# A change to a kernel

A Trainium2 kernel in raw Bass for eight cores. Each change is traced through the code before it is run; then its result is given, and at the end why.

## The inputs

From the reference program:

~~~python
kernel_name = 'mk_conv_preact_d4_conv_nhwc256_r4_4f69e1'
~~~

The reference program's inputs, by name, type and shape, before any split over the cores:

~~~text
x: float32 [2, 64, 64, 64]
L0_conv_kernel: float32 [3, 3, 2, 32, 64]
L0_conv_bias: float32 [64]
L1_conv_W: float32 [64, 64]
L2_conv_W: float32 [64, 64]
L3_conv_W_in: float32 [256, 64]
L3_conv_conv_w: float32 [128, 1, 4]
L3_conv_conv_b: float32 [128]
L3_conv_W_out: float32 [64, 128]
~~~

## The kernel

This version passes the check below. Parts that the changes do not touch are left out, as marked.

~~~python
from contextlib import ExitStack
import concourse.bass as bass
from concourse import mybir
F32 = mybir.dt.float32
F16 = mybir.dt.float16
U32 = mybir.dt.uint32
ALU = mybir.AluOpType
ACT = mybir.ActivationFunctionType
CORES = 8
B, IMG, C = 2, 64, 64
SHARES = CORES // B
T = IMG * IMG
HALVES = 2
HC = HALVES * C
HT = T // HALVES
HROWS = IMG // HALVES
QT = T // SHARES
SEAMS = SHARES
CTX = C // 2
LAYERS = 2
BANK = 512
CHUNKS = HT // BANK
TILES = T // 128
HTILES = HT // 128
DI = 128
TAPS = 4
# ... lines 27 to 33 left out
STEP_TILES = 4
GROUPS = T // BANK
PCOLS = STEP_TILES * BANK
COLUMNS = 2
def blocks_in_order():
    order = []
    for g in range(0, GROUPS, COLUMNS):
        own = range(g, g + COLUMNS)
# ... lines 42 to 46 left out
BLOCKS = blocks_in_order()
STEPS = len(BLOCKS)
TURNED = [step for step, (a, g) in enumerate(BLOCKS) if a != g]
AHEAD = 3
TURN_LAG = 2
R_SLOTS, P_SLOTS, H_SLOTS, TURN_SLOTS = 2, 4, 3, 4
PAIRS = (0, 2)
Y_BANKS, Z_BANKS = (4, 5), (6, 7)
PARTIALS = [(g, a) for g in range(0, GROUPS, COLUMNS) for a in range(g + COLUMNS, GROUPS)]
# ... lines 56 to 59 left out
def partial_of(step):
    a, g = BLOCKS[step]
    first = g - g % COLUMNS
    return PARTIALS.index((first, a)) if a >= first + COLUMNS else None
def sum_order():
    order = []
    for step in range(STEPS + TURN_LAG):
        if is_turned(step - TURN_LAG):
            a, g = BLOCKS[step - TURN_LAG]
            n = partial_of(step - TURN_LAG)
            order.append(("turned", step - TURN_LAG, ("y", a) if n is None else ("z", n)))
        if step < STEPS:
            order.append(("direct", step, ("y", BLOCKS[step][1])))
    return order
SUMS = sum_order()
FIRST_SUM = {to: (kind, step) for kind, step, to in reversed(SUMS)}
LAST_SUM = {to: (kind, step) for kind, step, to in SUMS}
EMPTIED = [[] for _ in range(STEPS)]
# ... lines 78 to 83 stand in the diff
CROSSED = 2
NORMED = (slice(0, BANK), slice(BANK, 2 * BANK), slice(2 * BANK, HT))
SPREAD_BANKS = (4, 5)
VBATCH = 4
VALUE_BATCHES = HTILES // VBATCH
ROWS = BANK // IMG
LEAD = TAPS
STRIP_ROWS = HROWS + 2
TAP_ROWS = {0: 0, 2: CTX, 1: 2 * CTX}
CENTRE_ROW = 3 * CTX
NORM_PACK = 4
# ... lines 95 to 107 stand in the diff
    return 0 if n == 0 else n * ROWS + 2, (n + 1) * ROWS + 2
STRIP_INNER = slice(1, IMG - 1)
STRIP_EDGES = (
    (slice(TAP_ROWS[0], TAP_ROWS[0] + CTX), slice(IMG - 1, IMG)),
    (slice(TAP_ROWS[2], TAP_ROWS[2] + CTX), slice(0, 1)),
    (slice(TAP_ROWS[1], CENTRE_ROW + CTX), slice(0, IMG, IMG - 1)),
)
class Chain:
    def __init__(self, eng, sem):
        self.eng, self.sem, self.n = eng, sem, 0
    def link(self, ins):
        self.n += 1
        ins.then_inc(self.sem, 1)
        self.eng.wait_ge(self.sem, self.n)
def build(nc, x, x_strips, constants, conv_k, conv_b, w1, w2, w_in, dw_w, dw_b, w_out, out):
    with ExitStack() as ctx:
        def sb(name, shape, dt=F32):
            return ctx.enter_context(nc.sbuf_tensor(name, shape, dt))
        def sem(name):
            return ctx.enter_context(nc.semaphore(name))
        X = sb("X", [HC, HT])
        Xn = sb("Xn", [HC, HT])
        Hn, Hsq = sb("Hn", [HC, HT]), sb("Hsq", [HC, HT])
        XS = sb("XS", [128, T], F16)
        XR = sb("XR", [128, T], F16)
        TS = sb("TS", [128, HALVES, HTILES, 2 * C], F16)
        consts = sb("consts", [128, sum(CONST_WIDTHS)])
        starts = [sum(CONST_WIDTHS[:i]) for i in range(len(CONST_WIDTHS))]
        ident, quad_mean, strip_mean, tile_rows, mask = (
            consts[:, a:a + n] for a, n in zip(starts, CONST_WIDTHS))
        ones = sb("ones", [128, 128])
        conv_w = sb("conv_w", [128, 3, C])
        conv_seam = sb("conv_seam", [128, 2, SEAMS, C])
        conv_bias = sb("conv_bias", [HC, 1])
# ... lines 142 to 144 left out
        w_scaled = sb("w_scaled", [HC, LAYERS, HC])
        y_unscale = sb("y_unscale", [HC, LAYERS])
        w_in_nat = sb("w_in_nat", [DI, 2, C])
        w_out_nat = sb("w_out_nat", [C, DI])
        dw = sb("dw", [DI, TAPS])
        dw_bias = sb("dw_bias", [DI, 1])
        w_taps_nat = sb("w_taps_nat", [DI, TAPS, C])
        w_taps = sb("w_taps", [128, 2, DI])
        gate_abs = sb("gate_abs", [DI, C])
        gate_max = sb("gate_max", [DI, 1])
        gate_pow = sb("gate_pow", [DI, 1])
        gate_inv = sb("gate_inv", [DI, 1])
        gate_unscale = sb("gate_unscale", [DI, 1])
        gate_nat = sb("gate_nat", [DI, C])
        gate_t = sb("gate_t", [C, DI])
# ... lines 160 to 166 stand in the diff
        eps, unread = sb("eps", [HC, 1]), sb("unread", [HC, 1])
        gvar = sb("gvar", [HC, 1])
        gstd = sb("gstd", [HC, 1])
        rstd0 = sb("rstd0", [HC, 1])
        newton = sb("newton", [HC, 1])
        rhalf = sb("rhalf", [HC, 1])
        mhalf = sb("mhalf", [HC, 1])
        rstd = sb("rstd", [HC, 1])
        nshift = sb("nshift", [HC, 1])
        row_of = sb("row_of", [128, HTILES, HC])
        n2, nrm, nrt, inv = (sb(n, [128, 128]) for n in ("n2", "nrm", "nrt", "inv"))
        TW = sb("TW", [128, HALVES, HTILES, C])
        Rr = [sb(f"R{i}", [128, PCOLS])[:] for i in range(R_SLOTS)]
        turned_parts = sb("turned_parts", [128, 2 * TURN_SLOTS, PCOLS], F16)
        Th, Tl = ([turned_parts[:, 2 * i + part, :] for i in range(TURN_SLOTS)] for part in range(2))
        Pp = [sb(f"P{i}", [128, PCOLS])[:] for i in range(P_SLOTS)]
        Ph = [sb(f"Ph{i}", [128, PCOLS], F16)[:] for i in range(H_SLOTS)]
        Pl = [sb(f"Pl{i}", [128, PCOLS], F16)[:] for i in range(H_SLOTS)]
        strips = turned_parts[:].rearrange("p s n -> p (s n)")[:, 0:2 * HALVES * STRIP_ROWS * IMG].bitcast(F32).rearrange(
# ... lines 186 to 192 stand in the diff
        Yg = [Hsq[:, own_piece(n)] for n in range(OWN)]
        PS = ctx.enter_context(nc.psum_tensor("PS", [128, 8, BANK], F32))
        def value_sums(v):
            return PS[:, v, :].rearrange("p (k h d) -> p h k d", h=HALVES, d=C)
        consts_loaded, conv_w_loaded, sim_w_loaded, ssm_w_loaded = (
            sem(n) for n in ("consts_loaded", "conv_w_loaded", "sim_w_loaded", "ssm_w_loaded"))
        x_loaded = [sem(f"x_loaded{n}") for n in range(CHUNKS)]
        strip_loaded = [sem(f"strip_loaded{n}") for n in range(CHUNKS)]
        row_of_zeroed, rows_of_ready = sem("row_of_zeroed"), sem("rows_of_ready")
        ones_ready, zeros_ready, seam_w_ready = sem("ones_ready"), sem("zeros_ready"), sem("seam_w_ready")
        dve_step, epi_step = sem("dve_step"), sem("epi_step")
        wsq_ready, wnorm_ready, wstd_in, wstd_ready, wscaled_ready = (
            sem(n) for n in ("wsq_ready", "wnorm_ready", "wstd_in", "wstd_ready", "wscaled_ready"))
        wgate_ready, gate_lo_ready = sem("wgate_ready"), sem("gate_lo_ready")
        wtaps_ready, wtapsT_ready, w_last_ready = sem("wtaps_ready"), sem("wtapsT_ready"), sem("w_last_ready")
        stats_ready, gmean_ready, dev2_ready, gvar_ready, std_ready, norm_ready = (
            sem(n) for n in ("stats_ready", "gmean_ready", "dev2_ready", "gvar_ready", "std_ready", "norm_ready"))
        strip_dve_ready, strip_act_ready, conv_ready, x_updated = (
            sem(n) for n in ("strip_dve_ready", "strip_act_ready", "conv_ready", "x_updated"))
        h_ready, hsq_ready, hsq_last_ready, n2_ready, n2max_ready, nrm_ready, inv_ready = (
            sem(n) for n in ("h_ready", "hsq_ready", "hsq_last_ready", "n2_ready", "n2max_ready", "nrm_ready", "inv_ready"))
        bc_ready, xn_ready = sem("bc_ready"), sem("xn_ready")
        hi_ready = [sem(f"hi{h}_ready") for h in range(HALVES)]
        lo_ready = [sem(f"lo{h}_ready") for h in range(HALVES)]
        hi_crossed, lo_crossed = sem("hi_crossed"), sem("lo_crossed")
        moved1 = [sem(f"moved1_{i}") for i in range(CHUNKS)]
        t_ready, thi_ready, tlo_ready = sem("t_ready"), sem("thi_ready"), sem("tlo_ready")
# ... lines 220 to 243 stand in the diff
        ZEROS = 5
        CONV_LOADS = 7
        block = ctx.enter_context(nc.Block())
        @block.sync
        def _(sp):
            for n in range(CHUNKS):
                sp.dma_start(X[:, chunk(n)], x[:, chunk(n)]).then_inc(x_loaded[n], 16)
            sp.dma_start(consts[:], constants).then_inc(consts_loaded, 16)
            for n in range(CHUNKS):
                first, end = strip_part(n)
                sp.dma_start(strips[:, :, first:end, :], x_strips[:, :, first:end, :]).then_inc(strip_loaded[n], 16)
                if n == 0:
                    for kx in (0, 2):
                        sp.dma_start(conv_w[TAP_ROWS[kx]:TAP_ROWS[kx] + CTX, :, :],
                                     conv_k[:, kx, 0].rearrange("k c f -> c k f")).then_inc(conv_w_loaded, 16)
                    for ky in (0, 2):
                        sp.dma_start(conv_w[TAP_ROWS[1]:TAP_ROWS[1] + CTX, ky, :], conv_k[ky, 1, 0]).then_inc(
                            conv_w_loaded, 16)
                    sp.dma_start(conv_w[CENTRE_ROW:, 1, :], conv_k[1, 1, 1]).then_inc(conv_w_loaded, 16)
                    for h in range(HALVES):
                        sp.dma_start(conv_bias[half_of(h), :], conv_b.rearrange("(f o) -> f o", o=1)).then_inc(
                            conv_w_loaded, 16)
                if n == 1:
                    for l, w in enumerate((w1, w2)):
                        for h in range(HALVES):
                            sp.dma_start(w_diag[half_of(h), l, half_of(h)], w).then_inc(sim_w_loaded, 16)
# ... lines 270 to 273 left out
            for layer in range(LAYERS):
                for i in range(CHUNKS):
                    cols = chunk(CHUNKS + i)
# ... lines 277 to 292 left out
            sp.wait_ge(stored, 16 * OWN)
        @block.gpsimd
        def _(pool):
# ... lines 296 to 306 left out
            for side, ky in enumerate((0, 2)):
                for k in range(SEAMS):
                    nc.gpsimd.tensor_tensor(conv_seam[:, side, k, :], conv_w[:, ky, :],
                                            mask[:, k:k + 1].to_broadcast([128, C]), ALU.mult).then_inc(seam_w_ready, 1)
            pool.wait_ge(sim_w_loaded, 16 * LAYERS * HALVES)
            nc.gpsimd.tensor_tensor(w_sq[:], w_diag[:], w_diag[:], ALU.mult).then_inc(wsq_ready, 1)
            rows = half_of(1)
            for layer in range(LAYERS):
                for i in range(CHUNKS):
                    cols, at = chunk(i), chunk(CHUNKS + i)
                    pool.wait_ge(xn_ready, layer * CHUNKS + i + 1)
                    one = ones[rows, 0:1].to_broadcast([C, BANK])
                    nc.gpsimd.tensor_tensor(XR[rows, at], Xn[rows, cols], one, ALU.mult).then_inc(hi_ready[1], 1)
# ... lines 320 to 334 stand in the diff
                act.wait_ge(gmean_ready, done)
                nc.scalar.activation(dev2[:], PS[:, 6, 0:1], ACT.Square, bias=mv[:, 0:1], scale=-1.0).then_inc(dev2_ready, 1)
                act.wait_ge(gvar_ready, done)
                nc.scalar.activation(gstd[:], PS[:, 4, 0:1], ACT.Sqrt, bias=eps[:]).then_inc(std_ready, 1)
            act.wait_ge(zeros_ready, ZEROS)
            nc.scalar.activation(unread[:], eps[:], ACT.Sqrt)
            group_std(1)
            act.wait_ge(norm_ready, 1)
            for n in range(CHUNKS):
                act.wait_ge(strip_loaded[n], 16)
                first, end = strip_part(n)
                part = strip[1][:, first:end, STRIP_INNER]
                nc.scalar.activation(part, part, ACT.Identity, bias=nshift[:], scale=rstd[:]).then_inc(strip_act_ready, 1)
            act.wait_ge(wstd_in, 1)
            nc.scalar.activation(w_pow[:], w_pow[:], ACT.Sqrt).then_inc(wstd_ready, 1)
            for layer in range(LAYERS):
# ... lines 351 to 358 left out
                act.wait_ge(norm_ready, layer + 2)
# ... lines 360 to 369 left out
                for i in range(CROSSED):
                    act.wait_ge(xn_ready, layer * CHUNKS + i + 1)
                    cols = chunk(i)
                    nc.scalar.activation(XS[0:C, cols], Xn[0:C, cols], ACT.Copy).then_inc(hi_ready[0], 1)
                    nc.scalar.activation(XR[C:HC, cols], Xn[0:C, cols], ACT.Copy).then_inc(hi_crossed, 1)
                def relu(step):
                    at = layer * STEPS + step
                    if at >= R_SLOTS:
                        act.wait_ge(sq_done, at - R_SLOTS + 1)
                    for e in range(2):
                        bank = PAIRS[(at * 2 + e) % len(PAIRS)]
# ... lines 381 to 384 left out
                def square(step):
                    at = layer * STEPS + step
# ... lines 387 to 389 left out
                    nc.scalar.activation(Pp[at % P_SLOTS], Rr[at % R_SLOTS], ACT.Square).then_inc(sq_done, 1)
# ... lines 391 to 397 left out
            act.wait_ge(norm_ready, LAYERS + 2)
            own = half_of(0)
            for n in range(OWN):
                nc.scalar.activation(seq[C:2 * C, LEAD + n * PIECE:LEAD + (n + 1) * PIECE], X[own, own_piece(n)],
                                     ACT.Identity, bias=nshift[own, :], scale=rstd[own, :]).then_inc(seq_second_ready, 1)
            for n in range(OWN):
# ... lines 404 to 408 left out
        def _(dve):
            link = Chain(dve, dve_step).link
            for h in range(HALVES):
                nc.vector.memset(w_diag[half_of(h), :, half_of(1 - h)], 0.0).then_inc(zeros_ready, 1)
            nc.vector.memset(conv_w[TAP_ROWS[1]:TAP_ROWS[1] + CTX, 1, :], 0.0).then_inc(zeros_ready, 1)
            nc.vector.memset(conv_w[CENTRE_ROW:, 0:3:2, :], 0.0).then_inc(zeros_ready, 1)
            nc.vector.memset(eps[:], GN_EPS).then_inc(zeros_ready, 1)
            for n in range(CHUNKS):
# ... lines 417 to 424 stand in the diff
                nc.vector.reciprocal(rstd0[:], gstd[:])
                link(nc.vector.tensor_scalar(gvar[:], PS[:, 4, 0:1], GN_EPS, None, ALU.add))
                nc.vector.scalar_tensor_tensor(out=newton[:], in0=rstd0[:], scalar=rstd0[:, 0:1], in1=gvar[:],
                                               op0=ALU.mult, op1=ALU.mult)
                nc.vector.tensor_scalar(rhalf[:], rstd0[:], -0.5, None, ALU.mult)
                link(nc.vector.scalar_tensor_tensor(out=mhalf[:], in0=gmean[:], scalar=0.5, in1=rstd0[:],
                                                    op0=ALU.mult, op1=ALU.mult))
                nc.vector.scalar_tensor_tensor(out=rstd[:], in0=newton[:], scalar=-3.0, in1=rhalf[:],
                                               op0=ALU.add, op1=ALU.mult)
                nc.vector.scalar_tensor_tensor(out=nshift[:], in0=newton[:], scalar=-3.0, in1=mhalf[:],
# ... lines 435 to 443 stand in the diff
                normalised(part, part, slice(0, HC))
                for rows, edge in STRIP_EDGES:
# ... lines 446 to 451 stand in the diff
                nc.vector.tensor_scalar(w_pow[:].rearrange(flat), PS[:, 4, 0:LAYERS * HC], 1e-30, None,
                                        ALU.max).then_inc(wstd_in, 1)
                dve.wait_ge(wstd_ready, 1)
                bits = w_pow[:].rearrange(flat).bitcast(U32)
                link(nc.vector.tensor_scalar(bits, bits, EXPONENT, None, ALU.bitwise_and))
                mirrored = w_sq[:].rearrange(flat).bitcast(U32)
                link(nc.vector.tensor_scalar(mirrored, bits, EXPONENT, None, ALU.bitwise_xor))
                nc.vector.scalar_tensor_tensor(out=w_scaled[:], in0=w_diag[:], scalar=T_SCALE / 2, in1=w_sq[:],
                                               op0=ALU.mult, op1=ALU.mult).then_inc(wscaled_ready, 1)
            def output_scales():
                dve.wait_ge(wscaled_ready, 1)
                for l in range(LAYERS):
                    ins = nc.vector.scalar_tensor_tensor(out=w_sq[:, l, :], in0=w_pow[:, l, :],
                                                         scalar=1.0 / (T_SCALE * P_SCALE), in1=ident,
                                                         op0=ALU.mult, op1=ALU.mult)
                link(ins)
                link(nc.vector.tensor_reduce(out=y_unscale[:], in_=w_sq[:], axis=mybir.AxisListType.X, op=ALU.add))
            def last_weights():
                dve.wait_ge(ssm_w_loaded, 16 * 4)
                for i in range(TAPS):
                    ins = nc.vector.tensor_scalar(w_taps_nat[:, i, :], w_in_nat[:, 0, :], dw[:, TAPS - 1 - i:TAPS - i], None,
                                                  ALU.mult)
                ins.then_inc(wtaps_ready, 1)
                gate = w_in_nat[:, 1, :]
                link(nc.vector.scalar_tensor_tensor(out=gate_abs[:], in0=gate, scalar=-1.0, in1=gate, op0=ALU.mult,
                                                    op1=ALU.max))
                link(nc.vector.tensor_reduce(out=gate_max[:], in_=gate_abs[:], axis=mybir.AxisListType.X, op=ALU.max))
# ... lines 479 to 482 left out
                nc.vector.tensor_scalar(gate_unscale[:], gate_pow[:], 1.0 / (T_SCALE * XN_SCALE), None, ALU.mult)
                nc.vector.tensor_scalar(gate_nat[:], gate, gate_inv[:, 0:1], T_SCALE, ALU.mult, ALU.mult).then_inc(
                    wgate_ready, 1)
            def split_gate():
                dve.wait_ge(w_last_ready, 1)
# ... lines 488 to 501 stand in the diff
            for layer in range(LAYERS):
                group_norm(layer + 2)
                dve.wait_ge(norm_ready, layer + 2)
                for cols in NORMED:
                    normalised(Hn[:, cols], X[:, cols], slice(0, HC)).then_inc(h_ready, 1)
                dve.wait_ge(h_ready, (layer + 1) * len(NORMED))
                last = chunk(CHUNKS - 1)
                nc.vector.tensor_tensor(Hsq[:, last], Hn[:, last], Hn[:, last], ALU.mult).then_inc(hsq_last_ready, 1)
# ... lines 510 to 513 left out
                link(nc.vector.scalar_tensor_tensor(out=nrt[:], in0=nrm[:], scalar=-0.5 * XN_SCALE, in1=nrm[:],
                                                    op0=ALU.mult, op1=ALU.mult))
                link(nc.vector.tensor_tensor(nrt[:], nrt[:], n2[:], ALU.mult))
                nc.vector.scalar_tensor_tensor(out=inv[:], in0=nrt[:], scalar=1.5 * XN_SCALE, in1=nrm[:],
                                               op0=ALU.add, op1=ALU.mult).then_inc(inv_ready, 1)
                def value_parts(half):
                    dve.wait_ge(tw_ready, (layer + 1) * VALUE_BATCHES)
                    nc.vector.tensor_copy(TS[:, half, :, 0:C], TW[:, half]).then_inc(thi_ready, 1)
                    dve.wait_ge(thi_ready, layer * HALVES + half + 1)
                    nc.vector.tensor_tensor(TS[:, half, :, C:2 * C], TW[:, half], TS[:, half, :, 0:C],
                                            ALU.subtract).then_inc(tlo_ready, 1)
                def unit_vectors(i):
                    dve.wait_ge(bc_ready, layer * CHUNKS + i + 1)
                    cols = chunk(i)
                    nc.vector.tensor_tensor(Xn[:, cols], PS[:, SPREAD_BANKS[i % 2], :], Hn[:, cols], ALU.mult).then_inc(
                        xn_ready, 1)
                def unit_vectors_lo(i):
                    rows, cols = half_of(0), chunk(i)
                    dve.wait_ge(hi_ready[0], layer * CHUNKS + i + 1)
                    nc.vector.tensor_tensor(XR[rows, cols], Xn[rows, cols], XS[rows, cols], ALU.subtract).then_inc(
                        lo_ready[0], 1)
                    dve.wait_ge(lo_ready[0], layer * CHUNKS + i + 1)
                    nc.vector.tensor_copy(XS[C:HC, cols], XR[rows, cols]).then_inc(lo_crossed, 1)
# ... lines 537 to 540 left out
                for i in range(CROSSED, CHUNKS):
                    unit_vectors(i)
                    rows, cols = half_of(0), chunk(i)
                    dve.wait_ge(xn_ready, layer * CHUNKS + i + 1)
                    nc.vector.tensor_copy(XS[rows, cols], Xn[rows, cols]).then_inc(hi_ready[0], 1)
                    dve.wait_ge(hi_ready[0], layer * CHUNKS + i + 1)
                    nc.vector.tensor_copy(XR[C:HC, cols], XS[rows, cols])
                    unit_vectors_lo(i)
                def part_hi(step):
                    at, n = layer * STEPS + step, nth_turned(layer, step)
# ... lines 551 to 557 stand in the diff
                    at, n = layer * STEPS + step, nth_turned(layer, step)
# ... lines 559 to 574 stand in the diff
                    wait_summed(dve, layer, ("y", group))
                    for part in range(2):
                        add_to_image(group, Y_BANKS[group % len(Y_BANKS)], y_used, part)
                def add_partial(n):
                    wait_summed(dve, layer, ("z", n))
# ... lines 580 to 586 stand in the diff
                        part_lo(step)
                    if step == 0:
                        value_parts(0)
                    if step == 4:
                        value_parts(1)
                    if (layer, step) == (0, 1):
                        output_scales()
                    if (layer, step) == (0, 16):
                        last_weights()
                    if (layer, step) == (1, 6):
# ... lines 597 to 602 stand in the diff
                            add_sums(group)
                        if group >= CHUNKS and LAST_ADDED[group] == to:
                            dve.wait_ge(x_added, added)
                            ins = statistics(group - CHUNKS)
# ... lines 607 to 617 stand in the diff
                dve.wait_ge(h_hi_ready, n + 1)
                nc.vector.scalar_tensor_tensor(out=Hs[C:2 * C, own_piece(n)], in0=tokens, scalar=XN_SCALE,
                                               in1=Hs[0:C, own_piece(n)], op0=ALU.mult, op1=ALU.subtract).then_inc(
                    h_lo_ready, 1)
            def into_image(n):
                dve.wait_ge(o_ready, n + 1)
                nc.vector.tensor_tensor(X[own, own_piece(n)], PS[0:C, 4 + n, 0:PIECE], X[own, own_piece(n)],
                                        ALU.add).then_inc(x_final, 1)
            for n in range(OWN):
                dve.wait_ge(silu_done, n + 1)
                nc.vector.scalar_tensor_tensor(out=Yg[n], in0=Su[n], scalar=4.0, in1=Sz[n],
                                               op0=ALU.mult, op1=ALU.mult).then_inc(gated_ready, 1)
# ... lines 630 to 633 left out
        def _(pe):
            mm = nc.tensor.matmul
# ... lines 636 to 638 left out
            def group_means(done, means=quad_mean):
                keep_warm(WARM_PRODUCTS[done - 1][0])
                pe.wait_ge(stats_ready, done)
                ins = mm(PS[:, 6, 0:1], quad_mean, mv[:, 0:1], start=True, stop=True)
                if means is not quad_mean:
                    ins = mm(PS[:, 6, 1:2], means, mv[:, 0:1], start=True, stop=True)
                ins.then_inc(gmean_ready, 1)
                mm(PS[:, 4, 0:1], means, mv[:, 1:2], start=True, stop=False)
                pe.wait_ge(dev2_ready, done)
                mm(PS[:, 4, 0:1], means, dev2[:], start=False, stop=True).then_inc(gvar_ready, 1)
                keep_warm(WARM_PRODUCTS[done - 1][1])
# ... lines 650 to 655 left out
            for n in range(CHUNKS):
                pe.wait_ge(strip_dve_ready, n + 1)
                pe.wait_ge(strip_act_ready, n + 1)
                seam_above = n % 2 == 0
                seam_ky, full_ky = (0, 2) if seam_above else (2, 0)
                beside = slice(0, IMG) if seam_above else slice(BANK - IMG, BANK)
                rest = slice(IMG, BANK) if seam_above else slice(0, BANK - IMG)
# ... lines 663 to 681 stand in the diff
                       stop=True).then_inc(wnorm_ready, 1)
            def transpose_last_weights():
                pe.wait_ge(wtaps_ready, 1)
                for s in range(2):
                    nc.tensor.transpose(PS[:, 3, s * DI:(s + 1) * DI],
                                        w_taps_nat[:, 2 * s:2 * s + 2, :].rearrange("d t c -> d (t c)"), ident)
# ... lines 688 to 691 left out
            for layer in range(LAYERS):
# ... lines 693 to 695 left out
                def values(v):
                    for i in range(VBATCH):
                        k = v * VBATCH + i
                        ins = mm(PS[:, v, i * HC:(i + 1) * HC],
                                 Hn[:, k * 128:(k + 1) * 128], w_scaled[:, layer, :], start=True, stop=True)
                    ins.then_inc(t_ready, 1)
                def spread(i):
                    if i >= 2:
                        pe.wait_ge(xn_ready, layer * CHUNKS + i - 1)
                    for k in range(STEP_TILES):
                        ins = mm(PS[:, SPREAD_BANKS[i % 2], k * 128:(k + 1) * 128], row_of[:, i * STEP_TILES + k, :], inv[:],
# ... lines 707 to 714 left out
                for n in range(CHUNKS):
# ... lines 716 to 719 left out
                    for k in range(n * HTILES // CHUNKS, (n + 1) * HTILES // CHUNKS):
                        at = LAST_ROW - k // NORM_PACK * HALVES
                        rows = slice(k % NORM_PACK * 32, (k % NORM_PACK + 1) * 32)
                        ins = mm(PS[rows, 7, 0:128], tile_rows[:, at:at + 32], Hsq[:, k * 128:(k + 1) * 128],
# ... lines 724 to 733 left out
                def similarities(step):
                    a, g = BLOCKS[step]
                    queries, at = chunk(g), layer * STEPS + step
# ... lines 737 to 742 left out
                    for jj in range(STEP_TILES):
                        pair = at * 2 + jj // 2
                        bank = PAIRS[pair % len(PAIRS)] + jj % 2
# ... lines 746 to 750 left out
                        keys = XS[:, j * 128:(j + 1) * 128]
                        mm(PS[:, bank, :], keys, XS[:, queries], start=True, stop=False)
                        ins = mm(PS[:, bank, :], keys, XR[:, queries], start=False, stop=True)
                        if jj % 2 == 1:
                            ins.then_inc(s_ready, 1)
                def values_of(group, tile):
                    return divmod(group * STEP_TILES + tile, HTILES)
                def wait_bank(kind, step, to):
                    if FIRST_SUM[to] != (kind, step):
                        return
                    if to[0] == "z":
                        n = layer * len(PARTIALS) + to[1]
                        if n >= len(Z_BANKS):
                            pe.wait_ge(z_used, n - len(Z_BANKS) + 1)
                    else:
                        n = layer * GROUPS + to[1]
                        if n >= len(Y_BANKS):
                            pe.wait_ge(y_used, n - len(Y_BANKS) + 1)
                def weighted_sums(step):
                    a, g = BLOCKS[step]
                    n, to = nth_turned(layer, step), ("y", g)
                    pe.wait_ge(pl_ready, n + 1)
                    pe.wait_ge(tlo_ready, layer * HALVES + a // CHUNKS + 1)
                    wait_bank("direct", step, to)
                    first, last = FIRST_SUM[to] == ("direct", step), LAST_SUM[to] == ("direct", step)
                    for jj in range(STEP_TILES):
                        half, tile = values_of(a, jj)
                        for part in (Ph, Pl):
                            ins = mm(PS[:, Y_BANKS[g % len(Y_BANKS)], :], TS[:, half, tile, :],
                                     part[n % H_SLOTS][:, jj * BANK:(jj + 1) * BANK],
                                     start=(first and jj == 0 and part is Ph),
                                     stop=(last and jj == STEP_TILES - 1 and part is Pl))
                    ins.then_inc(pv_done, 1)
                def whole_weighted_sums(step):
                    a, g = BLOCKS[step]
                    at, to = layer * STEPS + step, ("y", g)
                    pe.wait_ge(sq_done, at + 1)
                    if step == 0:
# ... lines 789 to 815 stand in the diff
                        similarities(similar)
                    if is_turned(step - TURN_LAG):
                        turned_sums(step - TURN_LAG)
                    if step < STEPS:
                        if is_turned(step):
# ... lines 821 to 823 left out
                pe.wait_ge(z_used, (layer + 1) * len(PARTIALS))
            group_means(LAYERS + 2)
            pe.wait_ge(w_last_ready, 1)
            pe.wait_ge(gate_lo_ready, 2)
            pe.wait_ge(before_ready, 2)
            def out_product(n):
                pe.wait_ge(gated_ready, n + 1)
                mm(PS[0:C, 4 + n, 0:PIECE], w_outT[:], Yg[n], start=True, stop=True).then_inc(o_ready, 1)
            for n in range(OWN):
                pe.wait_ge(seq_first_ready, n + 1)
                pe.wait_ge(seq_second_ready, n + 1)
                at = LEAD - 1 + n * PIECE
# ... lines 836 to 838 left out
                pe.wait_ge(h_lo_ready, n + 1)
                mm(PS[:, n, PIECE:2 * PIECE], gate_hi[:], Hs[:, own_piece(n)], start=True, stop=False)
                mm(PS[:, n, PIECE:2 * PIECE], gate_lo[:], Hs[:, own_piece(n)], start=False, stop=True).then_inc(uz_ready, 1)
# ... lines 842 to 845 left out
_WEIGHTS = ['L0_conv_kernel', 'L0_conv_bias', 'L1_conv_W', 'L2_conv_W', 'L3_conv_W_in', 'L3_conv_conv_w',
            'L3_conv_conv_b', 'L3_conv_W_out']
def kernel(**inputs):
# ... lines 849 to 854 left out
    weights = {f"in_{name}_dram": _np.ascontiguousarray(inputs[name]) for name in _WEIGHTS}
# ... lines 856 to 861 left out
    for core in range(CORES):
        b, q = divmod(core, SHARES)
        turned = _np.roll(x[b], -q * turn, axis=0)
        rows = turned.reshape(HALVES, HT, C).transpose(0, 2, 1).reshape(HC, HT)
# ... lines 866 to 884 left out
~~~

## The check

Each version is built for the chip and then run in the instruction-level simulator with its race detector on. The run must end, and the outputs must be finite and agree with the reference within bounds. A version can fail by a data race, a semaphore race, a deadlock, NaN or inf, wrong values, a read of memory that it has not written, or a refusal by the build. The simulator fills memory that was never written with NaN and refuses most reads of bytes that still belong to an earlier tile. The race detector takes semaphore waits and drains, with what follows from them, as order. Queue order serves between TensorE's matmuls and transposes, except in the row-tile case below; on another engine it does not order a compute instruction's write after an earlier compute instruction's read, whatever the distance. It also counts as data races, when nothing orders them, two engines on one PSUM bank and 32-partition quadrant, reads included; two matmuls from different row tiles of one tiling mode into one bank and quadrant; and two Pool instructions in which different Q7 cores both read or both write the same 16 partitions, the cores being counted from each operand's start partition. A wait on an engine's compute instruction covers its earlier compute instructions. Most reads of SBUF or PSUM bytes last written under another tensor's name are refused, padding included.

## Change 1, to the kernel above

~~~diff
--- before.py
+++ after.py
@@ -78,6 +78,8 @@
 for kind, step, to in SUMS:
     if LAST_SUM[to] == (kind, step):
         EMPTIED[min(step + (TURN_LAG if kind == "turned" else 0) + 1, STEPS - 1)].append(to)
+def y_bank(group, within):
+    return Z_BANKS[0] if group == GROUPS - 1 and within.start else Y_BANKS[group % len(Y_BANKS)]
 def group_of(to):
     return PARTIALS[to[1]][1] if to[0] == "z" else to[1]
 LAST_ADDED = {group_of(to): to for added in EMPTIED for to in added}
@@ -95,13 +97,21 @@
 LAST_ROW = (HTILES // NORM_PACK - 1) * HALVES
 CONST_WIDTHS = (128, HC, 128, LAST_ROW + 32, SEAMS)
 START_WARM = 13
-WARM_PRODUCTS = ((0, 11), (10, 3), (6, 8), (10, 12))
+STRIPS_FIRST = 2
+WARM_PRODUCTS = ((0, 7), (10, 3), (6, 8), (10, 12))
 OWN = 4
 PIECE = QT // OWN
 def half_of(h):
     return slice(h * C, (h + 1) * C)
 def chunk(n):
     return slice(n * BANK, (n + 1) * BANK)
+SHARED_COLS = [chunk(n) for n in range(CHUNKS - 1)] + [
+    slice(HT - BANK, HT - BANK // 2), slice(HT - BANK // 2, HT)]
+LAST_HALVES = 2
+WITHIN_HALVES = (slice(0, BANK // 2), slice(BANK // 2, BANK))
+SPARE_BANK = 5
+def conv_bank(n, within):
+    return SPARE_BANK if n == CHUNKS - 1 and within.start >= BANK // 2 else n
 def own_piece(n):
     return slice(n * PIECE, (n + 1) * PIECE)
 def strip_part(n):
@@ -160,7 +170,7 @@
         gate_hi = sb("gate_hi", [2 * C, DI], F16)
         gate_lo = sb("gate_lo", [2 * C, DI], F16)
         w_outT = sb("w_outT", [DI, C])
-        bn = sb("bn", [HC, CHUNKS, 6])
+        bn = sb("bn", [HC, len(SHARED_COLS), 6])
         mv = sb("mv", [HC, 2])
         gmean = sb("gmean", [HC, 1])
         dev2 = sb("dev2", [HC, 1])
@@ -186,7 +196,6 @@
             "p (h r w) -> p h r w", h=HALVES, w=IMG)
         strip = [strips[:, h] for h in range(HALVES)]
         seq = sb("seq", [2 * C, LEAD + QT])
-        before = sb("before", [HC, TAPS - 1])
         Hs = sb("Hs", [2 * C, QT], F16)
         Su = [Xn[:, own_piece(n)] for n in range(OWN)]
         Sz = [Xn[:, own_piece(OWN + n)] for n in range(OWN)]
@@ -220,24 +229,30 @@
         s_ready, relu_done, sq_done, ph_done, pl_ready, pv_done, turned_used, x_added, y_used, z_used, tw_ready = (
             sem(n) for n in ("s_ready", "relu_done", "sq_done", "ph_done", "pl_ready", "pv_done", "turned_used", "x_added",
                              "y_used", "z_used", "tw_ready"))
+        last_half_summed = sem("last_half_summed")
         turned = [sem(f"turned{i}") for i in range(TURN_SLOTS)]
         def nth_turned(layer, step):
             return layer * len(TURNED) + turned_before(step)
         def wait_turned(eng, n):
             eng.wait_ge(turned[n % TURN_SLOTS], 32 * (n // TURN_SLOTS + 1))
+        def wait_direct(eng, layer, step):
+            if step == STEPS - 1:
+                eng.wait_ge(last_half_summed, (layer + 1) * LAST_HALVES)
+            else:
+                eng.wait_ge(pv_done, layer * (STEPS - 1) + step + 1)
         def wait_weights_used(eng, layer, step):
             if is_turned(step):
                 eng.wait_ge(pl_ready, nth_turned(layer, step) + 1)
             else:
-                eng.wait_ge(pv_done, layer * STEPS + step + 1)
+                wait_direct(eng, layer, step)
         def wait_summed(eng, layer, to):
             kind, step = LAST_SUM[to]
             if kind == "turned":
                 eng.wait_ge(turned_used, nth_turned(layer, step) + 1)
             else:
-                eng.wait_ge(pv_done, layer * STEPS + step + 1)
-        before_normed, before_ready, seq_first_ready, seq_second_ready, h_hi_ready, h_lo_ready = (
-            sem(n) for n in ("before_normed", "before_ready", "seq_first_ready", "seq_second_ready", "h_hi_ready",
+                wait_direct(eng, layer, step)
+        masked_ready, before_ready, seq_first_ready, seq_second_ready, h_hi_ready, h_lo_ready = (
+            sem(n) for n in ("masked_ready", "before_ready", "seq_first_ready", "seq_second_ready", "h_hi_ready",
                              "h_lo_ready"))
         uz_ready, silu_done, gated_ready, o_ready, x_final, stored = (
             sem(n) for n in ("uz_ready", "silu_done", "gated_ready", "o_ready", "x_final", "stored"))
@@ -320,15 +335,6 @@
                     pool.wait_ge(hi_ready[1], layer * CHUNKS + i + 1)
                     nc.gpsimd.tensor_tensor(XS[rows, at], Xn[rows, cols], XR[rows, at], ALU.subtract).then_inc(
                         lo_ready[1], 1)
-            other = half_of(1)
-            pool.wait_ge(norm_ready, LAYERS + 2)
-            nc.gpsimd.tensor_scalar(before[other, :], X[other, HT - (TAPS - 1):HT], gmean[other, 0:1], rstd[other, 0:1],
-                                    ALU.subtract, ALU.mult).then_inc(before_normed, 1)
-            pool.wait_ge(before_normed, 1)
-            nc.gpsimd.tensor_scalar(seq[0:C, 1:LEAD - 1], before[other, 1:TAPS - 1], mask[other, 0:1], None,
-                                    ALU.mult).then_inc(before_ready, 1)
-            nc.gpsimd.tensor_scalar(seq[C:2 * C, 1:LEAD], before[other, :], mask[other, 0:1], None,
-                                    ALU.mult).then_inc(before_ready, 1)
         @block.scalar
         def _(act):
             def group_std(done):
@@ -417,8 +423,8 @@
                 dve.wait_ge(x_loaded[n], 16)
                 ins = nc.vector.bn_stats(bn[:, n, :], X[:, chunk(n)])
             link(ins)
-            def group_norm(done, mean_column=0):
-                nc.vector.bn_aggr(mv[:], bn[:].rearrange("p n s -> p (n s)")).then_inc(stats_ready, 1)
+            def group_norm(done, mean_column=0, entries=len(SHARED_COLS)):
+                nc.vector.bn_aggr(mv[:], bn[:, 0:entries, :].rearrange("p n s -> p (n s)")).then_inc(stats_ready, 1)
                 dve.wait_ge(dev2_ready, done)
                 nc.vector.tensor_copy(gmean[:], PS[:, 6, mean_column:mean_column + 1])
                 dve.wait_ge(std_ready, done)
@@ -435,9 +441,7 @@
                                                op0=ALU.add, op1=ALU.mult).then_inc(norm_ready, 1)
             def normalised(out_, in_, rows):
                 return nc.vector.tensor_scalar(out_, in_, gmean[rows, 0:1], rstd[rows, 0:1], ALU.subtract, ALU.mult)
-            group_norm(1, mean_column=1)
-            dve.wait_ge(norm_ready, 1)
-            for n in range(CHUNKS):
+            def normalise_strips(n):
                 dve.wait_ge(strip_loaded[n], 16)
                 first, end = strip_part(n)
                 part = strip[0][:, first:end, STRIP_INNER]
@@ -446,6 +450,11 @@
                     part = strips[rows, :, first:end, edge]
                     ins = normalised(part, part, rows)
                 ins.then_inc(strip_dve_ready, 1)
+            def add_conv(n, cols):
+                within = slice(cols.start - n * BANK, cols.stop - n * BANK)
+                nc.vector.scalar_tensor_tensor(out=X[:, cols], in0=PS[:, conv_bank(n, within), within],
+                                               scalar=conv_bias[:, 0:1], in1=X[:, cols], op0=ALU.add,
+                                               op1=ALU.add).then_inc(x_updated, 1)
             def scale_value_weights():
                 flat = "p l n -> p (l n)"
                 dve.wait_ge(wnorm_ready, 1)
@@ -488,14 +497,19 @@
                 for half in (half_of(0), half_of(1)):
                     nc.vector.tensor_tensor(gate_lo[half, :], gate_t[:], gate_hi[0:C, :], ALU.subtract).then_inc(
                         gate_lo_ready, 1)
+            group_norm(1, mean_column=1, entries=CHUNKS)
+            dve.wait_ge(norm_ready, 1)
+            for n in range(STRIPS_FIRST):
+                normalise_strips(n)
             dve.wait_ge(conv_w_loaded, 16 * CONV_LOADS)
-            for n in range(CHUNKS):
+            for n, cols in enumerate(SHARED_COLS):
                 dve.wait_ge(conv_ready, n + 1)
-                nc.vector.scalar_tensor_tensor(out=X[:, chunk(n)], in0=PS[:, n, :], scalar=conv_bias[:, 0:1],
-                                               in1=X[:, chunk(n)], op0=ALU.add, op1=ALU.add).then_inc(x_updated, 1)
+                add_conv(min(n, CHUNKS - 1), cols)
                 dve.wait_ge(x_updated, n + 1)
-                ins = nc.vector.bn_stats(bn[:, n, :], X[:, chunk(n)])
+                ins = nc.vector.bn_stats(bn[:, n, :], X[:, cols])
                 if n == 0:
+                    for later in range(STRIPS_FIRST, CHUNKS):
+                        normalise_strips(later)
                     scale_value_weights()
             link(ins)
             added = 0
@@ -551,7 +565,7 @@
                     dve.wait_ge(sq_done, at + 1)
                     if n >= H_SLOTS:
                         before_layer, before_n = divmod(n - H_SLOTS, len(TURNED))
-                        dve.wait_ge(pv_done, before_layer * STEPS + TURNED[before_n] + 1)
+                        wait_direct(dve, before_layer, TURNED[before_n])
                         wait_turned(dve, n - H_SLOTS)
                     nc.vector.tensor_copy(Ph[n % H_SLOTS], Pp[at % P_SLOTS]).then_inc(ph_done, 1)
                 def part_lo(step):
@@ -559,16 +573,17 @@
                     dve.wait_ge(ph_done, n + 1)
                     nc.vector.tensor_tensor(Pl[n % H_SLOTS], Pp[at % P_SLOTS], Ph[n % H_SLOTS],
                                             ALU.subtract).then_inc(pl_ready, 1)
-                def add_to_image(group, bank, freed, part):
+                def add_to_image(group, bank, freed, part, within=slice(0, BANK)):
                     nonlocal added
-                    rows, cols = half_of(group // CHUNKS), chunk(group % CHUNKS)
+                    rows, first = half_of(group // CHUNKS), group % CHUNKS * BANK
+                    cols = slice(first + within.start, first + within.stop)
                     dve.wait_ge(x_added, added)
                     ins = nc.vector.scalar_tensor_tensor(
-                        out=X[rows, cols], in0=PS[part * C:(part + 1) * C, bank, :],
+                        out=X[rows, cols], in0=PS[part * C:(part + 1) * C, bank, within],
                         scalar=y_unscale[rows, layer:layer + 1], in1=X[rows, cols], op0=ALU.mult, op1=ALU.add)
                     ins.then_inc(x_added, 1)
                     added += 1
-                    if part:
+                    if part and within.stop == BANK:
                         dve.wait_ge(x_added, added)
                         dve.sem_inc(freed, 1)
                 def add_sums(group):
@@ -580,7 +595,16 @@
                     for part in range(2):
                         add_to_image(PARTIALS[n][1], Z_BANKS[n % len(Z_BANKS)], z_used, part)
                 def statistics(n):
-                    return nc.vector.bn_stats(bn[:, n, :], X[:, chunk(n)])
+                    return nc.vector.bn_stats(bn[:, n, :], X[:, SHARED_COLS[n]])
+                def add_last_sums():
+                    group = GROUPS - 1
+                    for n in range(LAST_HALVES):
+                        dve.wait_ge(last_half_summed, layer * LAST_HALVES + n + 1)
+                        for part in range(2):
+                            add_to_image(group, y_bank(group, WITHIN_HALVES[n]), y_used, part, WITHIN_HALVES[n])
+                        dve.wait_ge(x_added, added)
+                        ins = statistics(CHUNKS - 1 + n)
+                    return ins
                 for step in range(STEPS):
                     if is_turned(step):
                         part_hi(step)
@@ -597,6 +621,9 @@
                         split_gate()
                     for to in EMPTIED[step]:
                         group = group_of(to)
+                        if group == GROUPS - 1 and LAST_ADDED[group] == to:
+                            ins = add_last_sums()
+                            continue
                         if to[0] == "z":
                             add_partial(to[1])
                         else:
@@ -607,11 +634,16 @@
                 link(ins)
             group_norm(LAYERS + 2)
             dve.wait_ge(norm_ready, LAYERS + 2)
-            own = half_of(0)
+            own, other = half_of(0), half_of(1)
             for n in range(OWN):
                 at = LEAD - 1 + n * PIECE
                 normalised(seq[0:C, at:at + PIECE], X[own, own_piece(n)], own).then_inc(seq_first_ready, 1)
-            for n in range(OWN):
+                if n == 0:
+                    nc.vector.tensor_tensor(rstd0[:], rstd[:], mask[:, 0:1], ALU.mult).then_inc(masked_ready, 1)
+                    dve.wait_ge(masked_ready, 1)
+                    for rows, columns in ((half_of(0), TAPS - 2), (half_of(1), TAPS - 1)):
+                        nc.vector.tensor_scalar(seq[rows, 1:1 + columns], X[other, HT - columns:HT], gmean[other, 0:1],
+                                                rstd0[other, 0:1], ALU.subtract, ALU.mult).then_inc(before_ready, 1)
                 tokens = seq[0:C, LEAD - 1 + n * PIECE:LEAD - 1 + (n + 1) * PIECE]
                 dve.wait_ge(seq_first_ready, n + 1)
                 nc.vector.tensor_scalar(Hs[0:C, own_piece(n)], tokens, XN_SCALE, None, ALU.mult).then_inc(h_hi_ready, 1)
@@ -663,19 +695,23 @@
                 def operand(h, ky, cols):
                     first = n * ROWS + ky + cols.start // IMG
                     return strip[h][:, first:first + (cols.stop - cols.start) // IMG, :].rearrange("p r w -> p (r w)")
-                for h in range(HALVES):
-                    mm(PS[half_of(h), n, :], conv_w[:, 1, :], operand(h, 1, slice(0, BANK)), start=True, stop=False)
-                for h in range(HALVES):
-                    mm(PS[half_of(h), n, rest], conv_w[:, seam_ky, :], operand(h, seam_ky, rest), start=False, stop=False)
-                pe.wait_ge(seam_w_ready, 2 * SEAMS)
-                for h in range(HALVES):
-                    seam = (h * CHUNKS + n + 1) // 2 % SEAMS
-                    mm(PS[half_of(h), n, beside], conv_seam[:, 0 if seam_above else 1, seam, :],
-                       operand(h, seam_ky, beside), start=False, stop=False)
-                for h in range(HALVES):
-                    ins = mm(PS[half_of(h), n, :], conv_w[:, full_ky, :], operand(h, full_ky, slice(0, BANK)), start=False,
-                             stop=True)
-                ins.then_inc(conv_ready, 1)
+                def taps(h, ky, cols, weights, start=False, stop=False):
+                    return mm(PS[half_of(h), conv_bank(n, cols), cols], weights, operand(h, ky, cols), start=start, stop=stop)
+                for cols in [slice(0, BANK)] if n < CHUNKS - 1 else WITHIN_HALVES:
+                    touched = slice(max(beside.start, cols.start), min(beside.stop, cols.stop))
+                    untouched = slice(max(rest.start, cols.start), min(rest.stop, cols.stop))
+                    for h in range(HALVES):
+                        taps(h, 1, cols, conv_w[:, 1, :], start=True)
+                    for h in range(HALVES):
+                        taps(h, seam_ky, untouched, conv_w[:, seam_ky, :])
+                    if touched.start < touched.stop:
+                        pe.wait_ge(seam_w_ready, 2 * SEAMS)
+                        for h in range(HALVES):
+                            seam = (h * CHUNKS + n + 1) // 2 % SEAMS
+                            taps(h, seam_ky, touched, conv_seam[:, 0 if seam_above else 1, seam, :])
+                    for h in range(HALVES):
+                        ins = taps(h, full_ky, cols, conv_w[:, full_ky, :], stop=True)
+                    ins.then_inc(conv_ready, 1)
                 if n == 0:
                     pe.wait_ge(wsq_ready, 1)
                     mm(PS[:, 4, 0:LAYERS * HC], ones[:], w_sq[:].rearrange("p l n -> p (l n)"), start=True,
@@ -789,27 +825,35 @@
                         pe.wait_ge(xn_ready, (layer + 1) * CHUNKS)
                     wait_bank("direct", step, to)
                     first, last = FIRST_SUM[to] == ("direct", step), LAST_SUM[to] == ("direct", step)
-                    for jj in range(STEP_TILES):
-                        half, tile = values_of(a, jj)
-                        ins = mm(PS[half_of(jj % 2), Y_BANKS[g % len(Y_BANKS)], :], TW[:, half, tile, :],
-                                 Pp[at % P_SLOTS][:, jj * BANK:(jj + 1) * BANK], start=(first and jj < 2),
-                                 stop=(last and jj >= STEP_TILES - 2))
-                    ins.then_inc(pv_done, 1)
+                    for cols in [slice(0, BANK)] if step < STEPS - 1 else WITHIN_HALVES:
+                        for jj in range(STEP_TILES):
+                            half, tile = values_of(a, jj)
+                            ins = mm(PS[half_of(jj % 2), y_bank(g, cols), cols], TW[:, half, tile, :],
+                                     Pp[at % P_SLOTS][:, jj * BANK + cols.start:jj * BANK + cols.stop],
+                                     start=(first and jj < 2), stop=(last and jj >= STEP_TILES - 2))
+                        if step == STEPS - 1:
+                            ins.then_inc(last_half_summed, 1)
+                    if step < STEPS - 1:
+                        ins.then_inc(pv_done, 1)
                 def turned_sums(step):
                     a, g = BLOCKS[step]
                     n, partial = nth_turned(layer, step), partial_of(step)
                     to = ("y", a) if partial is None else ("z", partial)
-                    bank = Y_BANKS[a % len(Y_BANKS)] if partial is None else Z_BANKS[partial % len(Z_BANKS)]
                     wait_turned(pe, n)
                     wait_bank("turned", step, to)
+                    if to == ("y", GROUPS - 1):
+                        pe.wait_ge(z_used, (layer + 1) * len(PARTIALS) - 1)
                     first, last = FIRST_SUM[to] == ("turned", step), LAST_SUM[to] == ("turned", step)
                     for b in range(STEP_TILES):
                         half, tile = values_of(g, b)
                         for part in (Th, Tl):
                             keys = part[n % TURN_SLOTS].rearrange("p (j b r) -> p b j r", j=STEP_TILES, r=128)[:, b]
-                            ins = mm(PS[:, bank, :].rearrange("p (j r) -> p j r", r=128), TS[:, half, tile, :], keys,
-                                     start=(first and b == 0 and part is Th),
-                                     stop=(last and b == STEP_TILES - 1 and part is Tl))
+                            for cols in WITHIN_HALVES if to == ("y", GROUPS - 1) else [slice(0, BANK)]:
+                                bank = y_bank(a, cols) if partial is None else Z_BANKS[partial % len(Z_BANKS)]
+                                ins = mm(PS[:, bank, cols].rearrange("p (j r) -> p j r", r=128), TS[:, half, tile, :],
+                                         keys[:, cols.start // 128:cols.stop // 128],
+                                         start=(first and b == 0 and part is Th),
+                                         stop=(last and b == STEP_TILES - 1 and part is Tl))
                     ins.then_inc(turned_used, 1)
                 for step in range(STEPS + TURN_LAG):
                     for similar in range(0 if step == 0 else step + AHEAD, min(step + AHEAD + 1, STEPS)):
~~~

### Trace

1. Hunks in order.
 - `y_bank`: group 7, non-zero start, goes to bank 6.
 - Constants: `WARM_PRODUCTS` first pair 11→7, `SHARED_COLS` with five entries, `conv_bank` sending the last chunk's second half to bank 5.
 - `bn` grows to [128,5,6] and `before` goes.
 - `last_half_summed` and `wait_direct`: `pv_done` now counts 35 per layer. `before_normed` becomes `masked_ready`.
 - The Pool tail is removed.
 - `group_norm` takes `entries`. Strips 2 and 3 are normalised inside the conv loop. `add_conv` is new.
 - DVE `part_hi`, `add_to_image` and `add_last_sums` for group 7.
 - DVE tail writes `seq` lead columns through `rstd0`.
 - PE conv taps split for n=3; PE last direct step and turned sum split across banks 5 and 6.

2. Sizes: T=4096, GROUPS=8, CHUNKS=4, HT=2048. `PARTIALS` has 6+4+2+0=12 entries. Blocks with a≥g number 36, so STEPS would be 36 with 28 turned. Group 7 has bank 7%2→5 and X rows 64..127, columns 1536..2047. SBUF growth is 24−12 bytes; a rough total near 196 KiB stays clear of 208.

3. PE conv, n=0: seam_above, `beside` 0:64, `rest` 64:512, cols 0:512. `touched`=0:64, `untouched`=64:512, bank 0, as before. n=3: `beside` 448:512, `rest` 0:448. First half: `touched`=448:256, skipped; `untouched`=0:256, bank 3. Second half: `touched`=448:512, `untouched`=256:448, and both have start≥256, so bank 5. Operand rows use `cols.start // IMG`, giving 0, 4 and 7, matching. Each half begins with `start=True` in its own bank, and h separates quadrants, so no bits of a live sum are cleared.

4. Does DVE collide with PE on bank 3 or 5? DVE add 3 waits `conv_ready` 4 and reads bank 3 while PE writes bank 5. Add 4 waits `conv_ready` 5. Spread later writes bank 5 behind `inv_ready`, a later DVE instruction that covers the read. `keep_warm`'s bank is in an unprinted line. Bank 6 would already clash with DVE's `gmean` copy, which is not ordered before the second `keep_warm`; banks 0..3 would clash with conv adds. Bank 5 would already meet the old group 7 read, unless an unseen wait holds it. Bank 4 would clash in the same way with the reads of `PS[:, 4, 0:1]`, so bank 7 is left, and the change does not read it anew.

5. Can the delayed strips deadlock? DVE publishes strips 0 and 1, then waits `conv_w_loaded` and `conv_ready` 1. PE conv 0 needs `strip_dve_ready` 1, `strip_act_ready` 1 and `seam_w_ready` 8; none needs DVE's later work. DVE then normalises strips 2 and 3 before waiting `wnorm_ready`, which PE gives after conv 0. Conv 2 needs `strip_dve_ready` 3, now given. ACT reaches `wstd_in` after four strips gated only by loads. No cycle.

6. WAR on `gmean`, `rstd`, `nshift`: strips 2 and 3 read `gmean` and `rstd` on DVE, `rstd` and `nshift` on ACT, and `group_norm(2)` rewrites them. `strip_dve_ready` 4 → PE → `conv_ready` 4 and 5 → DVE wait orders this, and `strip_act_ready` 4 does so for ACT. Strips 2 and 3 cover rows 18..33; conv 0 and 1 read rows 0..17, so the new overlap is disjoint.

7. `bn`: `group_norm(1)` reads entries 0:4, written by the four initial `bn_stats` and linked. Later norms read five, written by n=0..4. Inside `normalise_strips` the name `ins` is local, so the closing `link(ins)` takes entry 4's `bn_stats`. Entries now cover 512,512,512,256,256 columns. Are they weighted? Six words per entry leave room for counts; the Trainium skill does not say how the aggregate weighs them. This stays a small numeric risk.

8. `pv_done`: layer 0 steps 0..34 give 35; layer 1 step s gives 35+s+1, matching `layer * (STEPS - 1) + step + 1`. The last step gives `last_half_summed` 1,2 then 3,4. All four printed waits moved to `wait_direct`. PE completes matmuls in order, so each value has one meaning.

9. Group 7 sums. `turned_sums` for ("y",7) comes from block (7,6). `keys` is [128,4,128]; slices 0:2 and 2:4 match the [128,2,128] output. Both banks get `start` on b=0, Th, if turned is first. The last direct step then adds with start False into bank 5 columns 0:256 and bank 6 columns 256:512.

10. Is the turned sum really before the direct one? It runs two iterations after (7,6). If (7,6) is step 33, it runs in iteration 35 before direct 35; if step 34, it would follow, and `last_half_summed` would be early. The ordering lines inside `blocks_in_order` are left out, so no fault can be rested on them. `LAST_ADDED` reaching the new branch with ("y",7) fits either.

11. Is bank 6 free then? Even partials use bank 6: index 10 is its last user, index 11 is in bank 7. The wait `z_used >= (layer+1)*12 - 1` means 11 freed, thus 0..10 under the in-order freeing that `wait_bank` also relies on. Taking pair 4 as steps 26..32, partial 10 ends at turned step 30 and DVE empties it at step 33, before anything needing PE iteration 35. No deadlock. Bank 5 waits `y_used` ≥6 (layer 1: 14), which frees group 5.

12. `add_last_sums`: n=0 waits 1, reads bank 5 while PE writes bank 6; n=1 waits 2, reads bank 6. Columns: first=1536, giving 1536:1792 and 1792:2048, equal to `SHARED_COLS[3]` and `[4]`. `x_added` is waited before each `bn_stats`. `y_used` rises once, only at `within.stop == BANK` and part 1, so eight per layer. Bank 6 is next written by `group_means` behind `stats_ready`, a later DVE instruction. Partial 11 and group 6 precede group 7 in `EMPTIED[35]`, under step 10's order, and `ins` from the function feeds `link(ins)`.

13. DVE tail. `rstd0` is overwritten after its readers `newton`, `rhalf` and `mhalf`, all covered by the `link` on `mhalf`. `rstd` is behind the `norm_ready` wait, and `mask` was loaded before PE's `quad_mean` products, which use the same `consts` tile. Both tensor inputs start at partition 0, so the two-quadrant hazard is absent. `masked_ready` is waited before use.

14. `seq[0:64,1:3]` takes X[other,2046:2048] and `seq[64:128,1:4]` takes X[other,2045:2048], the same elements as through `before`. (x−mean)·(rstd·mask) equals the old value. Input, `gmean` and `rstd0` all use rows 64..127. ACT writes columns from 4 up, so there is no overlap. `before_ready` reaches 2, which PE awaits. The removed Pool `norm_ready` wait guarded only the removed reads.

15. Weighing: no fault appears in the printed lines. The riskiest new access is PE writing group 7's second half into bank 6, closed by `pe.wait_ge(z_used, (layer + 1) * len(PARTIALS) - 1)`. Residual doubt lies in the unseen block order and `keep_warm` bank, and in unequal statistics counts. The forecast is a pass.

Verdict before the run: it passes the check (chance of passing: 80 in 100).

### Result

The version passed the check.

## Why change 1 passed

A near version failed with a data race:

~~~text
PsumBankConflict: PSUM bank conflict (core 0): DVE READ(PS) and the earlier PE WRITE(PS) both use PSUM bank 3, partitions 0-31, and nothing orders them: the earlier instruction is PE instruction #62 and engine DVE is only synchronized with PE instructions through #55.
Prior Instruction I-2142 :  PE Matmult out=[dt.float32@PS_set+1792:[[4096, 64], [1, 256]]] in=[dt.float32@turned_parts_set+1792:[[8192, 128], [1, 256]], dt.float32@conv_w_set:[[192, 128], [1, 64]]] start_tensor_calc=False stop_tensor_calc=True tile_size=(128, 64) tile_position=(0, 0) 
[cut]
~~~

From that version to this one (the hunks that bear on the fault; 5 others are left out):

~~~diff
--- before.py
+++ after.py
@@ -107,4 +109,8 @@
     slice(HT - BANK, HT - BANK // 2), slice(HT - BANK // 2, HT)]
 LAST_HALVES = 2
+WITHIN_HALVES = (slice(0, BANK // 2), slice(BANK // 2, BANK))
+SPARE_BANK = 5
+def conv_bank(n, within):
+    return SPARE_BANK if n == CHUNKS - 1 and within.start >= BANK // 2 else n
 def own_piece(n):
     return slice(n * PIECE, (n + 1) * PIECE)
@@ -446,5 +452,6 @@
                 ins.then_inc(strip_dve_ready, 1)
             def add_conv(n, cols):
-                nc.vector.scalar_tensor_tensor(out=X[:, cols], in0=PS[:, n, cols.start - n * BANK:cols.stop - n * BANK],
+                within = slice(cols.start - n * BANK, cols.stop - n * BANK)
+                nc.vector.scalar_tensor_tensor(out=X[:, cols], in0=PS[:, conv_bank(n, within), within],
                                                scalar=conv_bias[:, 0:1], in1=X[:, cols], op0=ALU.add,
                                                op1=ALU.add).then_inc(x_updated, 1)
@@ -691,7 +697,6 @@
                     return strip[h][:, first:first + (cols.stop - cols.start) // IMG, :].rearrange("p r w -> p (r w)")
                 def taps(h, ky, cols, weights, start=False, stop=False):
-                    return mm(PS[half_of(h), n, cols], weights, operand(h, ky, cols), start=start, stop=stop)
-                parts = [slice(0, BANK)] if n < CHUNKS - 1 else [slice(0, BANK // 2), slice(BANK // 2, BANK)]
-                for cols in parts:
+                    return mm(PS[half_of(h), conv_bank(n, cols), cols], weights, operand(h, ky, cols), start=start, stop=stop)
+                for cols in [slice(0, BANK)] if n < CHUNKS - 1 else WITHIN_HALVES:
                     touched = slice(max(beside.start, cols.start), min(beside.stop, cols.stop))
                     untouched = slice(max(rest.start, cols.start), min(rest.stop, cols.stop))
~~~

The riskiest spot is the last conv chunk. It is now split so that DVE adds the first half while PE computes the second, and `conv_bank` keeps the two in different PSUM banks. For n=3 it returns 3 for columns 0:256 and `SPARE_BANK`, 5, for every slice starting at 256 or later. `add_conv` and `taps` both call it, so reader and writers agree.

The near version used `PS[half_of(h), n, cols]` and read `PS[:, n, ...]`. Its message names a PE write at PS+1792, which is 3·512+256: bank 3, second half. Counting from #55, the last matmul of the first half, the second half issues eight: two centre, two `untouched`, two `touched`, two `full_ky`. #62 is the seventh, the h=0 `full_ky` product, with `tile_position=(0, 0)`. DVE had waited only through #55, so its read is likely the first-half `add_conv`, after `conv_ready` 4.

The deciding rule, given by the message, the check and the PSUM page, is that two engines may not use one bank and quadrant unordered, even at disjoint columns.

The group 7 split uses the same cure: `y_bank` puts its second half in bank 6, held by `pe.wait_ge(z_used, (layer + 1) * len(PARTIALS) - 1)`. The near version's group 7 lines are not printed, so the run shown bears out only the conv split.

On a chip. No chip run of this version is shown, and a pass in the simulator leaves that open.

The trace in hindsight. The forecast was right. Steps 3 and 4 decided it: second half in bank 5, DVE add 3 reading bank 3. Steps 11 and 12 close the same risk for group 7.

Step 8 is false in "All four printed waits moved to `wait_direct`": the diff moves three, in `wait_weights_used`, `wait_summed` and `part_hi`.

Step 4 inferred the `keep_warm` bank by elimination, since its line is left out. Steps 10 and 11 rested on the unseen order in `blocks_in_order`, and step 7 left the weighting of unequal counts open. The pass settles these for the simulator: no conflict, no early `last_half_summed`, values within bounds.

To carry over. When a PSUM result is split so that one engine drains a part while PE still writes the rest, check that the parts lie in different banks or quadrants, and that the borrowed bank's previous reader is waited for.
